# A change to a kernel

A Trainium2 kernel in raw Bass. Each change is traced through the code before it is run; then its result is given, and at the end why.

## The inputs

From the reference program:

~~~python
kernel_name = 'mk_pixart_seq_d2_seqx_r4_b3f794'
~~~

The reference program's inputs, by name, type and shape:

~~~text
x: float32 [2, 1024, 256]
cond_1024: float32 [2, 256]
ctx_1024: float32 [2, 154, 256]
L0_xcond_ln_gamma: float32 [256]
L0_xcond_ln_beta: float32 [256]
L0_xcond_Wq: float32 [256, 256]
L0_xcond_Wk: float32 [256, 256]
L0_xcond_Wv: float32 [256, 256]
L0_xcond_router_W: float32 [768, 3]
L0_xcond_router_b: float32 [3]
L0_xcond_e_w1: float32 [3, 768, 512]
L0_xcond_e_b1: float32 [3, 512]
L0_xcond_e_w2: float32 [3, 512, 256]
L0_xcond_e_b2: float32 [3, 256]
L0_xcond_gate_w1: float32 [768, 256]
L0_xcond_gate_b1: float32 [256]
L0_xcond_gate_w2: float32 [256, 256]
L0_xcond_gate_b2: float32 [256]
L0_xcond_out_w: float32 [256, 256]
L0_xcond_out_b: float32 [256]
L1_xcond_Wq: float32 [256, 256]
L1_xcond_bq: float32 [256]
L1_xcond_Wkv: float32 [256, 512]
L1_xcond_bkv: float32 [512]
L1_xcond_Wp: float32 [256, 256]
L1_xcond_bp: float32 [256]
L1_xcond_Wss_q: float32 [256, 512]
L1_xcond_bss_q: float32 [512]
L1_xcond_Wss_kv: float32 [256, 512]
L1_xcond_bss_kv: float32 [512]
~~~

## The kernel

This version passes the check below. Parts that the changes do not touch are left out, as marked.

~~~python
from contextlib import ExitStack
import concourse.bass as bass
from concourse import mybir
F32 = mybir.dt.float32
F32R = mybir.dt.float32r
ALU = mybir.AluOpType
ACT = mybir.ActivationFunctionType
AX = mybir.AxisListType
P = 128
BATCH, SEQ, D, CTX = 2, 1024, 256, 154
KC = D // P
TILE = 256
# ... lines 13 to 16 left out
EXPERTS, RH = 3, 512
ZCOLS = D + EXPERTS * RH
UCOLS = 256
NU = ZCOLS // UCOLS
HEADS, DH = 16, D // 16
PAIRS = HEADS // 2
GROUPS = HEADS // 4
PACKS = GROUPS // 2
STACK = 96
# ... lines 26 to 36 left out
LAST = NT - 1
NEXT = LAST - 1
# ... lines 39 to 41 left out
C_ID, C_HEAD, C_ROW, C_PAIR, C_GROUP, C_SIGN, C_LOW, C_SEL = 0, 128, 130, 134, 136, 141, 142, 143
C_VEC = 151
BCOLS = 16
# ... lines 45 to 51 left out
def shape_constants(np):
    c = np.zeros((P, NCONST), np.float32)
    row = np.arange(P)
# ... lines 55 to 69 left out
def packed(np, v):
# ... lines 71 to 78 left out
    hidden = np.concatenate([v["L0_xcond_gate_w1"]] + [v["L0_xcond_e_w1"][e] for e in range(EXPERTS)], axis=1)
# ... lines 80 to 93 left out
    proj = v["L1_xcond_Wp"].reshape(HEADS, DH, D)[heads].reshape(PACKS, 2, 4, DH, D).transpose(2, 1, 3, 0, 4)
# ... lines 95 to 98 left out
    bias = np.concatenate([v["L0_xcond_gate_b1"], v["L0_xcond_e_b1"].reshape(-1)])
# ... lines 100 to 106 left out
STEPS = {
# ... lines 108 to 164 left out
    "vector": {
        "setup": ["zero", "fill"],
# ... lines 167 to 184 left out
        "init": ["b"],
        "evac": ["o"],
        "res": ["u", "x"],
        "qn": ["var", "shift"],
        "qlow": ["x0", "x1"],
        "query": ["q0", "q1"],
        "most": ["s"],
        "row": ["l"],
        "dup": ["d"],
        "sums": ["r"],
        "out": ["o"],
        "outl": ["l"],
        "proj": ["o"],
        "last": ["o"],
    },
    "gpsimd": {
# ... lines 201 to 208 left out
        "low": ["n"],
        "h": ["l"],
        "qn": ["rstd"],
        "sel": ["s"],
        "zero": ["h", "l0", "l1"],
        "bias": ["x"],
        "sum": ["s"],
    },
}
DELAY = {
    "tensor": {
        "norm": 1.4, "qx": 0.31, "prob": 1.4, "keyx": 0.3, "qx_last": 0.2,
    },
    "scalar": {
        "cv": -4.9, "ck": 0.3, "fold": 0.1, "vw": 0.54, "vt": 0.3, "w2": 0.6, "keyx": 0.6, "norm": 1.9, "att": 0.7,
        "logit": 1.7, "z": 0.81, "h": 0.3, "gate": 0.4, "qx": 0.4, "query": 0.1, "row": -0.4, "score": 0.2,
# ... lines 225 to 227 left out
    "vector": {
        "fold": -0.6, "vw": 0.6, "vt": 0.6, "w2": 0.6, "att": 0.2, "route": 0.4, "logit": 1.6, "z": 1, "evac": 0.5,
        "query": 0, "most": 0.43, "row": 0.4, "proj": 2.5, "last": -0.2, "key": 0.6, "mod": 0.1, "bq": -0.3, "cb": 0,
# ... lines 231 to 233 left out
    "gpsimd": {
        "h": 0.6, "ln": 0.86, "qn": -0.2, "low": 0.9, "keyn": 1.2, "split": 2.1,
    },
    "sync": {
        "query": 13.4, "row": -3.6, "proj": 1.5, "last": -2.1, "key": -0.9, "place": 11.3, "query_last": 3.7,
# ... lines 239 to 241 left out
LOOP = 2 * NU
AGAIN = TPB - 1
FIRST = 5
PLAN = {
    "dup": (37.2, 49.2), "za": -0.4, "step": 1.99, "z": 0.38, "h": 1.5, "p": 3.3, "again": -6.4, "vw": -38.8,
    "ln": -5.7, "norm": 1.6, "low": 6.6, "att": 7.9, "prob": 9.1, "route": 12.3, "logit": 14.4, "res": 17.4,
    "qn": 18.4, "shift": 18.5, "xhat": 19.3, "qx": 19.54, "qlow": 20.1, "query": 20.7,
    "most": (22.11, 22.29, 23.89, 24.92, 26.01, 26.34, 27.35, 28.05), "row": (29.2, 30.6),
# ... lines 250 to 256 stand in the diff
        "most": (21.92, 23.13, 24.17, 24.59, 25.33, 27.11, 27.44, 28.14), "qlow": 19.3, "query": 19.9, "qn": 17.5,
        "h": 1.3, "qx": 18.7, "xhat": 18.2,
    },
    1: {
        "logit": 15.4, "z": 0.62, "ln": 0.2,
    },
    2: {
        "ln": 0.2,
# ... lines 265 to 268 left out
    5: {
        "value": (33.8, 34.8, 35.8, 35.81),
    },
    6: {
        "init": 6.5, "score": (30.5, 30.6, 30.6, 31.3, 31.4, 31.6, 31.9, 31.9, 31.9, 32.5, 32.6, 33),
        "raw": (34.4, 34.5), "proj": 47.7, "most": (21.9, 22, 24.8, 25.8, 26.5, 27.3, 27.4, 28),
        "value": (31.83, 31.84, 34.15, 34.75), "norm": 1.79, "stack": (16.3, 16.7, 21.5, 21.9),
    },
    7: {
        "route": 13.2, "most": (19.2, 19.2, 19.3, 19.4, 19.4, 19.6, 20.3, 20.5), "init": 5.6, "sums": (28.4, 36), "bias": 21,
# ... lines 279 to 285 stand in the diff
    "vw": (1.6, 3, 3.8, 4.5, 6.1, 7.7, 8.2), "vt": (0.8, 2, 2.9, 3.9, 7.1, 9.1, 10.7),
    "unit": (0.99, 2.23, 3.75, 4.08, 9.23, 9.4, 9.94), "w2": (7.4, 10.3, 11.1, 13, 14.2, 17.9), "norm": -0.3,
    "low": 1.7, "att": 2, "prob": 2.8, "route": 3.8, "logit": 4.75, "cb": 4.3, "bq": 12.2, "split": (8.74, 13.12),
    "keyn": (11.4, 12.5), "keyx": (12.4, 13.8), "key": (13.4, 17.8), "mod": (9.2, 9.6, 10.3, 10.6), "ck": 10.8,
    "fold": (0.6, 12), "late": (6.6, 14.9), "ln": -6.8, "silu": -0, "group": 1.1, "gsplit": 5.6, "setup2": -12,
    "bias1": -7.9,
    "fill": (120.23, 120.27, 120.77, 120.82, 121.09, 121.76, 121.98, 127.05, 127.63, 128.86, 129.54, 129.71, 131.45, 131.47),
    "sel": 114.7, "unstack": 105, "bias2": (26.4, 26.7), "zero": 102.7,
}
def parts_of(t):
    return 2 if t == LAST else 1
def schedule():
    table = []
    def place(slot, *keys):
        for key in keys:
            table.append((slot, key))
    def plan(t, name):
        return PLAN_OF.get(t, {}).get(name, PLAN[name])
    for name in ("setup", "load", "warm"):
        place(-9, (name, 0))
    place(0, ("cv", 0), ("ck", 0), ("cv", 1))
    for name in ("ln", "silu", "group", "gsplit", "setup2", "bias1", "cb", "bq"):
        place(SETUP[name], (name, 0))
    for u in range(NU):
        place(SETUP["unit"][u], ("unit", u))
        place(SETUP["vw"][u], ("vw", 0, u))
        place(SETUP["vt"][u], ("vt", u))
    for name in ("norm", "low", "att", "prob", "route", "logit"):
        place(SETUP[name], (name, 0))
    for u in range(1, NU):
        place(SETUP["w2"][u - 1], ("w2", u))
    place(SETUP["ck"], ("ck", 1))
    for i in range(MODS):
        place(SETUP["mod"][i], ("mod", i))
    for i in range(2):
        for name in ("late", "split", "keyn", "keyx", "key", "fold"):
            place(SETUP[name][i], (name, i))
    for name in ("zero", "sel", "unstack"):
        place(SETUP[name], (name, 0))
    for i in range(2):
        place(SETUP["bias2"][i], ("bias2", i))
    for i in range(FILLS):
        place(SETUP["fill"][i], ("fill", i))
    for t in range(NT):
        at = FIRST + LOOP * t
        for u in range(NU):
            begin = at + u * plan(t, "step")
            for name in ("za", "z", "h", "p"):
                place(begin + plan(t, name), (name, t, u))
            if u == 0:
                place(begin + plan(t, "p"), ("gate", t))
            elif u % 2 == 0:
                place(begin + plan(t, "p"), ("evac", t, u // 2))
            if t == AGAIN:
                place(begin + plan(t, "again"), ("again", u))
                place(begin + plan(t, "vw"), ("vw", 1, u))
        if t:
            for name in ("ln", "norm", "low", "att", "prob", "route", "logit"):
                place(at - LOOP + plan(t, name), (name, t))
        for name in ("res", "qn", "shift", "xhat", "qx", "qlow", "query"):
            place(at + plan(t, name), (name, t))
        if t >= PLAIN:
            place(at + plan(t, "init"), ("init", t))
        for r in range(GROUPS):
            place(at + plan(t, "stack")[r], ("stack", t, r))
        for c in range(PAIRS):
            place(at + plan(t, "most")[c], ("most", t, 2 * c), ("most", t, 2 * c + 1))
        for w in range(SCORES):
            place(at + plan(t, "score")[w], ("score", t, w))
        for g in range(GROUPS):
            place(at + plan(t, "value")[g], ("value", t, g))
        for h in range(2):
            place(at + plan(t, "raw")[h], ("raw", t, h))
        if t < LAST:
# ... lines 360 to 366 stand in the diff
            for i in range(2):
                place(at + plan(t, "last")[i], ("last", i))
        elif t + SLOTS < NT:
            place(at + plan(t, "reload"), ("reload", t))
    return table
def order(engine):
    delays = DELAY[engine]
    def delay(key):
        return delays.get(f"{key[0]}_last" if key[1] == LAST else key[0], delays.get(key[0], 0.0))
    placed = [(slot + delay(key), key) for slot, key in schedule()]
# ... lines 377 to 383 stand in the diff
    "init": lambda t: t - PLAIN,
    "evac": lambda t, j: EXPERTS * t + j - 1, "most": lambda t, u: NSUB * PAIRS * t + u,
    "score": lambda t, w: SCORES * t + w, "value": lambda t, g: GROUPS * t + g,
    "raw": lambda t, h: 2 * t + h,
}
def ring_users():
    users = [key for key in order("tensor") if key[0] in ("most", "row", "score") or key[0:2] == ("vw", 1)]
    return {key: (n % MRING, users[n - MRING] if n >= MRING else None) for n, key in enumerate(users)}
def build(nc, a, out):
    with ExitStack() as ctx:
        def sem(name):
            return ctx.enter_context(nc.semaphore(name))
# ... lines 396 to 400 left out
        S = psum("score_banks", [P, MRING, 512])
        V0 = psum("value_bank", [P, 512])
        def halves(bank):
            return bank.rearrange("p (k n) -> p k n", k=2)
        at = [(nc.sbuf_base + 63) // 64 * 64]
        def put(name, shape, dt=F32, offset=None):
# ... lines 407 to 409 left out
            o = at[0] if offset is None else offset
            if offset is None:
                at[0] += (size + 31) // 32 * 32
# ... lines 413 to 422 left out
        CN = put("constants", [P, NCONST])
# ... lines 424 to 430 left out
        weights_at = at[0]
# ... lines 432 to 436 left out
        experts_at = at[0]
# ... lines 438 to 448 left out
        keys_at = at[0]
# ... lines 450 to 454 left out
        columns_at = at[0]
# ... lines 456 to 458 left out
        BQ = put("query_bias", [P, KC, BATCH])
# ... lines 460 to 474 left out
        PR = put("router_probs", [P, 2, NSUB, EXPERTS])
# ... lines 476 to 514 left out
        GWR, CBF, CBH, _ = run(hidden_at, [("gate_out_raw", [P, KC, D], F32), ("second_bias_full", [P, D], F32),
                                           ("second_bias_high", [P, D], F32R)])
        BR, BRH, BRL, _ = run(high_at, [("hidden_bias", [ZCOLS // BCOLS, BCOLS], F32), ("hidden_bias_high", [ZCOLS // BCOLS, BCOLS], F32R),
# ... lines 518 to 527 left out
        SD, AH, AL, PK, _ = out_buffers(exps_at, "")
        SDL, AHL, ALL, PKL, _ = out_buffers(weights_at, "last_")
# ... lines 530 to 532 left out
        QSL, RAWL, spare = run(experts_at, [
# ... lines 534 to 538 left out
        NMS, SELT, SELB, after = run(weights_at + 2 * 4 * KC * ZCOLS + 4 * ZCOLS, [
            ("max_halves", [MROWS, 2, TILE], F32R), ("head_rows_of_tails", [MROWS, PAIRS // 2, P], F32R), ("head_rows", [MROWS, PAIRS], F32R)])
# ... lines 541 to 544 left out
        XH2, KX, K1, after = run(R1, [("x_hat2", [P, 2, D], F32), ("ctx_mod_T", [P, KC, 224], F32),
                                      ("keys1", [P, KC, KCOLS], F32)])
        keep = R1 + 3 * 4 * KC * TILE
        assert after <= keep
        KMH, KML, VTM, after = run(keep, [("keys1_high", [P, KC, 2, CTX], F32R), ("keys1_low", [P, KC, 2, CTX], F32R),
                                          ("tail_values", [P, D], F32)])
        assert after <= exps_at
        WPR = put("proj_w_raw", [P, PACKS, D], offset=exps_at)
        at[0] = max(end1, end2)
        setup_at = at[0]
        CXL = put("context_tokens", [P, BATCH, 2, D])
        QL = put("queries_low", [P, KC, TILE], F32R, offset=at[0])
        WQR = put("query_w_raw", [P, KC, D])
        XH1 = put("x_hat1", [P, NSUB, D], offset=R1 + 2 * 4 * KC * TILE)
        BP, NMH, NML, _ = run(setup_at, [("proj_bias", [P, D], F32), ("max_high", [HEADS, TILE], F32R),
                                         ("max_low", [HEADS, TILE], F32R)])
        bias_at = at[0]
        BV = put("value_bias_row", [P, D])
        PP = put("pair_rows", [KROWS, 2, CTX], F32R)
        BX = put("expert_bias", [P, 2, D], offset=bias_at)
        BX3 = put("expert_bias3", [P, D], offset=columns_at)
        steps_of = {}
        def step_sem(engine, stage):
            made = sem(f"{engine}_{stage}")
# ... lines 569 to 580 left out
        (vector_setup, vector_bias1, vector_fold, vector_vw, vector_vt, vector_w2, vector_cb, vector_silu,
         vector_group, vector_mod, vector_bq, vector_keyn, vector_key, vector_ln, vector_att, vector_prob,
         vector_route, vector_logit, vector_z, vector_init, vector_evac, vector_res, vector_qn, vector_qlow,
         vector_query, vector_most, vector_row, vector_dup, vector_sums, vector_out, vector_outl, vector_proj,
# ... lines 585 to 589 left out
        vector_results = sem("vector_results")
        small_loaded = sem("small_loaded")
        fold_loaded = [sem(f"fold{u}_loaded") for u in range(1, NU)]
        gate_w_loaded = sem("gate_w_loaded")
        first_loaded = [sem(f"first{i}_loaded") for i in range(3)]
        bias_placed = sem("bias_placed")
        x_loaded = [sem(f"x_slot{i}_loaded") for i in range(SLOTS)]
        unit_loaded = [sem(f"unit_ring{i}_loaded") for i in range(URING)]
        hidden_bias_loaded = sem("hidden_bias_loaded")
        out_w_loaded = sem("out_w_loaded")
        broadcasts_loaded = sem("broadcasts_loaded")
        modulation_w_loaded = sem("modulation_w_loaded")
        kv_w_loaded = sem("kv_w_loaded")
        context_tokens_loaded = sem("context_tokens_loaded")
        value_b_loaded = sem("value_b_loaded")
        query_w_loaded = sem("query_w_loaded")
        proj_w_loaded = sem("proj_w_loaded")
        again_loaded = [sem(f"again_ring{i}_loaded") for i in range(2)]
        keys_placed = [sem(f"keys{b}_placed") for b in range(BATCH)]
        pair_placed = [sem(f"query_pairs{r}_placed") for r in range(GROUPS)]
# ... lines 610 to 615 stand in the diff
                return INSTANCE[key[0]](*key[1:])
            return key[1]
        def upto(semaphore, key, step):
            names = steps_of[id(semaphore)]
            return instance(key) * len(names) + names.index(step) + 1
        ring_of = ring_users()
        class Count:
            n = 0
            def one(self):
                self.n += 1
                return 1
# ... lines 627 to 641 left out
        def raw(ap):
            return ap.bitcast(F32)
# ... lines 644 to 651 left out
        def out_tiles(t):
            if t < NEXT:
                return SD, AH, AL, PK
            return (SDN, AHN, ALN, PKN) if t == NEXT else (SDL, AHL, ALL, PKL)
        own_rows, other_rows = CN[:, C_HEAD:C_HEAD + 1], CN[:, C_HEAD + 1:C_HEAD + 2]
        def parity(ap, heads, o, dims):
            return ap.rearrange(heads, q=PACKS, o=2, **dims)[:, :, o]
        def raw_of(t):
            return RAWL if t == LAST else RAW
# ... lines 661 to 664 left out
        def proj_bank(t, s):
            if t == LAST:
                return Z[:, s, 0:D]
            return (H if t == NEXT else V0)[:, D * s:D * s + D]
# ... lines 669 to 672 left out
        def tail_bank(u):
            return (S[:, 2, :], O, V0)[u] if u < 3 else S[:, 2, :]
# ... lines 675 to 678 left out
        def _(sp):
# ... lines 680 to 687 left out
            def load(key):
# ... lines 689 to 696 left out
                for i, part in enumerate((BRH, BRL)):
                    for b in range(BATCH):
                        row = STACK + 2 + i
                        sp.dma_start(raw(VWD[row:row + 1, b, :]), raw(part[:, :])).then_inc(bias_placed, 16)
# ... lines 701 to 758 left out
            def row(key):
# ... lines 760 to 763 left out
                high, low, rows = row_source(t, h)
# ... lines 765 to 778 left out
            def proj(key):
# ... lines 780 to 793 left out
                    sp.wait_ge(tensor_key, upto(tensor_key, ("key", 1), "vt"))
                sp.dma_start(WS[:, u % 2, :, :], a["units"][u, :, KC:2 * KC, :]).then_inc(again_loaded[u % 2], 16)
            def reload(key):
# ... lines 797 to 804 left out
        def _(act):
# ... lines 806 to 850 left out
            def w2(key):
                u = key[1]
                act.wait_ge(tensor_w2, upto(tensor_w2, key, "m"))
                nc.scalar.mul(W2h[:, 2 * (u - 1):2 * u, :], halves(V0[:, :]), 0.25).then_inc(scalar_w2, 1)
            def split(key):
                high, full, loaded = ((WQh, WQR, query_w_loaded), (WPh, WPR, proj_w_loaded))[key[1]]
                act.wait_ge(loaded, 16)
                nc.scalar.copy(high[:, :, :], full[:, :, :]).then_inc(scalar_split, 1)
            def expert_bias(key):
                i = key[1]
                act.wait_ge(tensor_bias2, upto(tensor_bias2, key, "m"))
                if i:
                    nc.scalar.copy(BX3[:, :], V0[:, 0:D]).then_inc(scalar_bias2, 1)
# ... lines 864 to 866 left out
                nc.scalar.copy(BX[:, :, :], halves(V0[:, :])).then_inc(scalar_bias2, 1)
            def keyx(key):
# ... lines 869 to 873 left out
                for m in range(KC):
                    nc.scalar.activation(KX[:, m, 0:CTX], S[:, 0, 160 * m:160 * m + CTX], ACT.Identity,
                                         scale=MOD[:, 4 + m, b:b + 1], bias=MOD[:, 6 + m, b:b + 1])
                    nc.scalar.activation(KX[:, m, CTX:CTX + TAIL], S[:, 0, 160 * m + P:160 * m + CTX], ACT.Identity,
                                         scale=MOD[:, 4 + m, b:b + 1], bias=MOD[:, 6 + m, b:b + 1]).then_inc(scalar_keyx, 1)
            def norm(key):
                t = key[1]
                act.wait_ge(tensor_norm, upto(tensor_norm, key, "t"))
                if t:
                    act.wait_ge(gpsimd_low, upto(gpsimd_low, ("low", t - 1), "n"))
                for m in range(KC):
                    nc.scalar.activation(NXf[:, m, :], H[:, TILE * m:TILE * m + TILE], ACT.Identity, scale=GAM[:, m:m + 1],
                                         bias=BET[:, m:m + 1]).then_inc(scalar_norm, 1)
            def low(key):
# ... lines 888 to 905 left out
            def logit(key):
                t = key[1]
                act.wait_ge(vector_logit, upto(vector_logit, key, "s"))
                for s in range(NSUB):
                    last = nc.scalar.activation(PR[:, t % 2, s, :], LG[:, s, :], ACT.Exp, bias=RT[:, 0, s:s + 1],
                                                accum_out=RT[:, 1, s:s + 1])
                last.then_inc(scalar_logit, 1)
            def hidden(key):
# ... lines 914 to 918 left out
                elif g == 0:
# ... lines 920 to 923 left out
            def high(key):
# ... lines 925 to 936 left out
            def x_hat(key):
                t = key[1]
                act.wait_ge(vector_qn, upto(vector_qn, ("qn", t), "shift"))
# ... lines 940 to 945 left out
                for s in range(NSUB):
                    last = nc.scalar.activation(XH1[:, s, :], X[:, t % SLOTS, s, :], ACT.Identity, scale=RS1[:, s:s + 1],
                                                bias=SF1[:, s:s + 1])
                last.then_inc(scalar_xhat, 1)
            def qx(key):
# ... lines 951 to 953 left out
                for m in range(KC):
                    nc.scalar.mul(XQh[:, m, :], H[:, TILE * m:TILE * m + TILE], MOD[:, m, b:b + 1]).then_inc(scalar_qx, 1)
            def query(key):
# ... lines 957 to 964 left out
                for f in range(KC):
                    nc.scalar.activation(QH[:, f, :], H[:, TILE * f:TILE * f + TILE], ACT.Identity,
                                         bias=BQ[:, f, b:b + 1]).then_inc(scalar_query, 1)
            def row(key):
                t, h = key[1:]
                act.wait_ge(tensor_row, upto(tensor_row, key, "m"))
                high, _, rows = row_source(t, h)
                if t == LAST:
                    act.wait_ge(gpsimd_sel, upto(gpsimd_sel, ("sel", 0), "s"))
                elif t:
                    act.wait_ge(maxima_placed, 16 * 4 * t)
                nc.scalar.mul(high, S[0:rows, ring_of[key][0], 0:TILE], -1.0).then_inc(scalar_row, 1)
            def score(key):
                t, w = key[1:]
                if w >= ERING:
                    act.wait_ge(tensor_value, upto(tensor_value, ("value", t, (w - ERING) // 3), "v"))
                elif t == LAST:
                    act.wait_ge(tensor_value, upto(tensor_value, ("value", NEXT, GROUPS - 1), "v"))
                elif t:
                    act.wait_ge(tensor_proj, upto(tensor_proj, ("proj", t - 1), "o"))
                act.wait_ge(tensor_score, upto(tensor_score, key, "s"))
                nc.scalar.activation(E[:, w % ERING, :], S[:, ring_of[key][0], :], ACT.Exp).then_inc(scalar_score, 1)
            def raws(key):
                t, h = key[1:]
                act.wait_ge(tensor_value, upto(tensor_value, ("value", t, 2 * h + 1), "v"))
                if t == LAST:
                    act.wait_ge(tensor_p, upto(tensor_p, ("p", LAST, NU - 1), "p"))
# ... lines 992 to 997 stand in the diff
                g = packs_of(t, h)
                act.wait_ge(vector_out, upto(vector_out, key, "o"))
                nc.scalar.copy(out_tiles(t)[1][:, g, :], out_tiles(t)[3][:, g, :]).then_inc(scalar_out, 1)
            parts = {"setup": setup, "silu": silu, "cv": context_v, "ck": context_k, "fold": fold, "gsplit": gate_split, "unit": unit, "vw": context_w, "vt": context_tail,
                     "w2": w2, "split": split, "bias2": expert_bias, "keyx": keyx, "norm": norm, "low": low, "att": att, "route": route, "logit": logit,
                     "z": hidden, "h": high, "gate": gate, "xhat": x_hat, "qx": qx, "query": query, "row": row,
                     "score": score, "raw": raws, "out": outs}
            for key in order("scalar"):
# ... lines 1006 to 1008 left out
        def _(dve):
            v = nc.vector
            results = Count()
            def statistics(own_sem, key, chunks, stats, mean_var, source):
                for s, rows in chunks:
                    v.bn_stats(stats[0:rows, s, :], source(s)[0:rows, :]).then_inc(vector_results, results.one())
                dve.wait_ge(vector_results, results.n)
                for s, rows in chunks:
                    v.bn_aggr(mean_var[0:rows, s, :], stats[0:rows, s, :]).then_inc(vector_results, results.one())
                dve.wait_ge(vector_results, results.n)
                v.tensor_scalar(mean_var[:, :, 1], mean_var[:, :, 1], EPS, None, ALU.add).then_inc(own_sem, 1)
            tokens = [(s, P) for s in range(NSUB)]
            def split_low(dst, full, high):
                return v.tensor_tensor(dst, full, raw(high), ALU.subtract)
# ... lines 1023 to 1028 left out
            def hidden_bias(key):
                dve.wait_ge(hidden_bias_loaded, 16)
                v.tensor_copy(BRH[:, :], BR[:, :]).then_inc(vector_results, results.one())
                dve.wait_ge(vector_results, results.n)
                split_low(BRL[:, :], BR[:, :], BRH[:, :]).then_inc(vector_bias1, 1)
            def silu(key):
                dve.wait_ge(scalar_silu, upto(scalar_silu, key, "tc"))
                v.scalar_tensor_tensor(out=COT[:, :, :], in0=TC[:, :, :], scalar=1.0, in1=CO[:, :, :],
                                       op0=ALU.add, op1=ALU.mult).then_inc(vector_silu, 1)
            def groups(key):
# ... lines 1039 to 1044 left out
                v.tensor_scalar(scales, scales, 1.0, None, ALU.add)
# ... lines 1046 to 1049 left out
            def mod(key):
# ... lines 1051 to 1054 left out
                v.scalar_tensor_tensor(out=MOD[:, m, :], in0=S[:, i % 2, 0:2 * BATCH].rearrange("p (m b) -> p m b", m=2),
                                       scalar=0.5, in1=BSS[:, m].unsqueeze(2).to_broadcast([P, 2, BATCH]),
                                       op0=ALU.mult, op1=ALU.add).then_inc(vector_mod, 1)
            def query_bias(key):
# ... lines 1059 to 1062 left out
                v.tensor_tensor(BQ[:, :, :], S[:, 1, 0:KC * BATCH].rearrange("p (f b) -> p f b", f=KC),
                                BQ0[:, :].unsqueeze(2).to_broadcast([P, KC, BATCH]), ALU.add).then_inc(vector_bq, 1)
            def fold(key):
# ... lines 1066 to 1072 left out
                v.tensor_copy(VRF[0:STACK, 1, 0:EXPERTS], S[0:STACK, 0, 4:4 + EXPERTS]).then_inc(vector_results, results.one())
                dve.wait_ge(vector_results, results.n)
                v.tensor_copy(VRC[:, b, :, 0:4], VRF[:, :, :]).then_inc(vector_results, results.one())
                dve.wait_ge(vector_results, results.n)
                split_low(VRC[:, b, 0, 4:8], VRF[:, 0, :], VRC[:, b, 0, 0:4])
                split_low(VRC[64:STACK, b, 1, 0:4], VRF[64:STACK, 1, :], VRC[64:STACK, b, 1, 0:4]).then_inc(vector_fold, 1)
                v.tensor_tensor(RC[:, b, :], S[:, 0, 8:8 + EXPERTS], RB[:, :], ALU.add).then_inc(vector_fold, 1)
# ... lines 1080 to 1093 left out
            def w2(key):
                u = key[1]
                dve.wait_ge(scalar_w2, upto(scalar_w2, key, "h"))
                v.scalar_tensor_tensor(out=W2l[:, 2 * (u - 1):2 * u, :], in0=halves(V0[:, :]), scalar=0.25,
                                       in1=raw(W2h[:, 2 * (u - 1):2 * u, :]), op0=ALU.mult, op1=ALU.subtract).then_inc(vector_w2, 1)
            def bias_out(key):
# ... lines 1100 to 1103 left out
                last.then_inc(vector_results, results.one())
                dve.wait_ge(vector_results, results.n)
                v.tensor_copy(CBH[:, :], CBF[:, :]).then_inc(vector_results, results.one())
                dve.wait_ge(vector_results, results.n)
                v.scalar_tensor_tensor(out=CB[:, :], in0=raw(CBH[:, :]), scalar=CN[:, C_HEAD:C_HEAD + 1], in1=CBF[:, :],
                                       op0=ALU.mult, op1=ALU.subtract).then_inc(vector_cb, 1)
# ... lines 1110 to 1117 left out
            def pair_keys(key):
# ... lines 1119 to 1154 left out
                v.tensor_tensor(VTM[:, :], S[:, 2, D:2 * D], BV[:, :], ALU.add).then_inc(vector_results, results.one())
                dve.wait_ge(vector_results, results.n)
# ... lines 1157 to 1168 left out
            def att(key):
# ... lines 1170 to 1176 left out
                v.tensor_tensor(LG[:, :, :], bank[:, :, CTX:CTX + EXPERTS],
                                RC[:, b, :].unsqueeze(1).to_broadcast([P, NSUB, EXPERTS]), ALU.add).then_inc(vector_att, 1)
# ... lines 1179 to 1187 left out
            def logit(key):
# ... lines 1189 to 1192 left out
                v.tensor_tensor(LG[:, :, :], LG[:, :, :], parts_of[:, 1, :, 0:EXPERTS], ALU.add).then_inc(vector_results, results.one())
                dve.wait_ge(vector_results, results.n)
                v.tensor_tensor(LG[:, :, :], LG[:, :, :], parts_of[:, 0, :, 0:EXPERTS], ALU.add).then_inc(vector_logit, 1)
# ... lines 1196 to 1198 left out
                v.reciprocal(RT[:, 2, :], RT[:, 1, :]).then_inc(vector_results, results.one())
                dve.wait_ge(vector_results, results.n)
# ... lines 1201 to 1203 left out
            def hidden(key):
                t, u = key[1:]
                dve.wait_ge(scalar_z, upto(scalar_z, key, "t"))
                v.scalar_tensor_tensor(out=TB[:, ring(t, u), :], in0=TB[:, ring(t, u), :], scalar=1.0,
                                       in1=Z[:, hidden_bank(t, u), :], op0=ALU.add, op1=ALU.mult).then_inc(vector_z, 1)
            def init(key):
# ... lines 1210 to 1213 left out
                for e in range(EXPERTS):
                    if e:
                        dve.wait_ge(vector_results, results.n)
                    for s in range(NSUB):
                        p, bias = PR[:, t % 2, s, e:e + 1], BX[:, e, :] if e < 2 else BX3[:, :]
                        if e == 0:
                            last = v.tensor_scalar(ACC[:, s, :], bias, p, None, ALU.mult)
                        else:
                            last = v.scalar_tensor_tensor(out=ACC[:, s, :], in0=bias, scalar=p, in1=ACC[:, s, :],
                                                          op0=ALU.mult, op1=ALU.add)
                    if e < EXPERTS - 1:
                        last.then_inc(vector_results, results.one())
                last.then_inc(vector_init, 1)
            def evac(key):
                t, j = key[1:]
                dve.wait_ge(tensor_p, upto(tensor_p, ("p", t, 2 * j), "p"))
                if j == 1 and t >= PLAIN:
                    dve.wait_ge(vector_init, upto(vector_init, ("init", t), "b"))
                elif j == 1:
# ... lines 1233 to 1235 left out
                for s in range(NSUB):
                    bank, p = O[:, D * s:D * s + D], PR[:, t % 2, s, j - 1:j]
                    if j == 1 and t < PLAIN:
                        last = v.tensor_scalar(ACC[:, s, :], bank, p, None, ALU.mult)
                    else:
                        last = v.scalar_tensor_tensor(out=ACC[:, s, :], in0=bank, scalar=p, in1=ACC[:, s, :],
                                                      op0=ALU.mult, op1=ALU.add)
                last.then_inc(vector_evac, 1)
            def res(key):
# ... lines 1245 to 1247 left out
                v.scalar_tensor_tensor(out=ACC[:, :, :], in0=G[:, :, :], scalar=1.0, in1=ACC[:, :, :],
                                       op0=ALU.add, op1=ALU.mult).then_inc(vector_res, 1)
                dve.wait_ge(vector_res, upto(vector_res, key, "u"))
                v.tensor_tensor(X[:, t % SLOTS, :, :], ACC[:, :, :], X[:, t % SLOTS, :, :], ALU.add).then_inc(vector_res, 1)
            def qn(key):
# ... lines 1253 to 1255 left out
            def shift(key):
                t = key[1]
                dve.wait_ge(gpsimd_qn, upto(gpsimd_qn, ("qn", t), "rstd"))
                v.scalar_tensor_tensor(out=SF1[:, :], in0=MV1[:, :, 0], scalar=-1.0, in1=RS1[:, :],
                                       op0=ALU.mult, op1=ALU.mult).then_inc(vector_qn, 1)
            def qlow(key):
                t = key[1]
                b = t // TPB
                dve.wait_ge(scalar_qx, upto(scalar_qx, ("qx", t), "x1"))
                for m in range(KC):
                    v.scalar_tensor_tensor(out=XQl[:, m, :], in0=H[:, TILE * m:TILE * m + TILE], scalar=MOD[:, m, b:b + 1],
                                           in1=raw(XQh[:, m, :]), op0=ALU.mult, op1=ALU.subtract).then_inc(vector_qlow, 1)
            def query(key):
# ... lines 1269 to 1271 left out
                for f in range(KC):
                    v.scalar_tensor_tensor(out=QL[:, f, :], in0=H[:, TILE * f:TILE * f + TILE], scalar=BQ[:, f, b:b + 1],
                                           in1=raw(QH[:, f, :]), op0=ALU.add, op1=ALU.subtract).then_inc(vector_query, 1)
            def most(key):
# ... lines 1276 to 1278 left out
                first, step = (c, PAIRS) if t < LAST else (8 * (c // 4) + c % 4, 4)
                v.tensor_reduce(MX[:, s, first:first + step + 1:step], S[:, ring_of[key][0], 0:2 * CTX].rearrange("p (j n) -> p j n", j=2),
                                AX.X, ALU.max).then_inc(vector_most, 1)
            def row(key):
                t, h = key[1:]
                high, low, rows = row_source(t, h)
                dve.wait_ge(scalar_row, upto(scalar_row, key, "h"))
                v.scalar_tensor_tensor(out=low, in0=S[0:rows, ring_of[key][0], 0:TILE], scalar=-1.0, in1=raw(high),
                                       op0=ALU.mult, op1=ALU.subtract).then_inc(vector_row, 1)
# ... lines 1288 to 1294 stand in the diff
                    dve.wait_ge(gpsimd_sum, upto(gpsimd_sum, ("sum", t), "s"))
# ... lines 1296 to 1304 stand in the diff
                g = packs_of(t, h)
                packed = out_tiles(t)[3][:, g, :]
                both = raw_of(t)[:, :, :].rearrange("p (q o) n -> p q o n", o=2)[:, g]
                dve.wait_ge(scalar_raw, upto(scalar_raw, ("raw", t, 1 if t < LAST else h), "v"))
                if t == NEXT:
                    dve.wait_ge(tensor_z, upto(tensor_z, ("z", LAST, NU - 1), "z"))
                v.tensor_scalar(packed, both[:, :, 0, :], own_rows, None, ALU.mult).then_inc(vector_results, results.one())
                dve.wait_ge(vector_results, results.n)
                v.scalar_tensor_tensor(out=packed, in0=both[:, :, 1, :], scalar=other_rows, in1=packed,
                                       op0=ALU.mult, op1=ALU.add).then_inc(vector_dup, 1)
            def outs(key):
                t, h = key[1:]
# ... lines 1317 to 1323 stand in the diff
                dve.wait_ge(vector_results, results.n)
                v.tensor_tensor(packed[:, g, :], packed[:, g, :], spread[:, g, :], ALU.mult).then_inc(vector_out, 1)
            def outs_low(key):
                t, h = key[1:]
                g = packs_of(t, h)
                _, high, low_, packed = out_tiles(t)
                dve.wait_ge(scalar_out, upto(scalar_out, key, "h"))
                split_low(low_[:, g, :], packed[:, g, :], high[:, g, :]).then_inc(vector_outl, 1)
            def last_add(key):
                i = key[1]
                dve.wait_ge(tensor_last, upto(tensor_last, key, "o"))
                dve.wait_ge(gpsimd_bias, upto(gpsimd_bias, ("bias", LAST), "x"))
                v.tensor_tensor(X[:, LAST % SLOTS, i, :], X[:, LAST % SLOTS, i, :], proj_bank(LAST, i),
                                ALU.add).then_inc(vector_last, 1)
            def proj(key):
                t = key[1]
                dve.wait_ge(tensor_proj, upto(tensor_proj, key, "o"))
                dve.wait_ge(gpsimd_bias, upto(gpsimd_bias, key, "x"))
                v.tensor_tensor(X[:, t % SLOTS, :, :], X[:, t % SLOTS, :, :], halves((H if t == NEXT else V0)[:, :]), ALU.add).then_inc(vector_proj, 1)
            parts = {"setup": setup, "bias1": hidden_bias, "silu": silu, "group": groups, "fold": fold,
                     "vw": context_w, "vt": context_tail, "w2": w2, "cb": bias_out, "mod": mod, "bq": query_bias, "keyn": keyn, "key": pair_keys, "ln": ln,
                     "att": att, "prob": prob, "route": route, "logit": logit, "z": hidden, "init": init, "evac": evac,
                     "res": res, "qn": qn, "shift": shift, "qlow": qlow, "query": query, "most": most, "row": row, "dup": dup, "outl": outs_low, "sums": sums,
                     "out": outs, "proj": proj, "last": last_add}
# ... lines 1348 to 1351 left out
        def _(pool):
# ... lines 1353 to 1371 left out
            def unit(key):
                u = key[1]
                pool.wait_ge(scalar_unit, upto(scalar_unit, key, "h"))
                nc.gpsimd.tensor_tensor(WNl[:, :, unit_columns(u)], U[:, u % URING, 0:KC, :],
                                        raw(WNh[:, :, unit_columns(u)]), ALU.subtract).then_inc(gpsimd_unit, 1)
            def gate_split(key):
                pool.wait_ge(scalar_gsplit, upto(scalar_gsplit, key, "h"))
                nc.gpsimd.tensor_tensor(GWl[:, :, :], GWR[:, :, :], raw(GWh[:, :, :]), ALU.subtract).then_inc(gpsimd_gsplit, 1)
            def keyn(key):
# ... lines 1381 to 1389 left out
                for s, rows in ((0, P), (1, TAIL)):
                    last = nc.gpsimd.tensor_scalar(XH2[0:rows, s, :], CXL[0:rows, b, s, :], MV2[0:rows, s, 0:1], RS2[0:rows, s:s + 1],
                                                   ALU.subtract, ALU.mult)
# ... lines 1393 to 1395 left out
            def qn(key):
                rstd(key, vector_qn, gpsimd_qn, RS1[:, :], MV1[:, :, 1])
            def zeros(key):
# ... lines 1399 to 1405 left out
                pool.wait_ge(gpsimd_low, upto(gpsimd_low, ("low", LAST), "n"))
                p.memset(raw(LKL[1][:, :, :]), 0.0).then_inc(gpsimd_zero, 1)
            def select(key):
# ... lines 1409 to 1417 left out
            def low(key):
                t = key[1]
                pool.wait_ge(scalar_low, upto(scalar_low, key, "n"))
                nc.gpsimd.tensor_tensor(NXl[:, t % 2, :, :], NXf[:, :, :], raw(NXh[:, t % 2, :, :]), ALU.subtract).then_inc(gpsimd_low, 1)
            def hidden(key):
# ... lines 1423 to 1427 left out
                nc.gpsimd.tensor_tensor(SL[:, ring(t, u), :], TB[:, ring(t, u), :], raw(SH[:, ring(t, u), :]),
                                        ALU.subtract).then_inc(gpsimd_h, 1)
            def norm(key):
# ... lines 1431 to 1436 left out
                for s in range(NSUB):
                    last = nc.gpsimd.tensor_scalar(XH0[:, s, :], X[:, t % SLOTS, s, :], MV0[:, s, 0:1], RS0[:, s:s + 1],
                                                   ALU.subtract, ALU.mult)
                last.then_inc(gpsimd_norm, 1)
            def prob(key):
# ... lines 1442 to 1448 left out
                nc.gpsimd.tensor_tensor(PB[:, :, 0:P], EB[:, :, 0:P], scale.to_broadcast([P, NSUB, P]), ALU.mult)
                nc.gpsimd.tensor_tensor(PB[:, :, P:P + STACK].rearrange("p s (j n) -> p s j n", j=3)[:, :, :, 0:TAIL],
                                        EB[:, :, P:CTX].unsqueeze(2).to_broadcast([P, NSUB, 3, TAIL]),
                                        scale.unsqueeze(3).to_broadcast([P, NSUB, 3, TAIL]), ALU.mult).then_inc(gpsimd_prob, 1)
            def split(key):
                low_, full, high = ((WQl, WQR, WQh), (WPl, WPR, WPh))[key[1]]
                pool.wait_ge(scalar_split, upto(scalar_split, key, "h"))
                nc.gpsimd.tensor_tensor(low_[:, :, :], full[:, :, :], raw(high[:, :, :]), ALU.subtract).then_inc(gpsimd_split, 1)
            def projection_bias(key):
# ... lines 1458 to 1461 left out
                x = X[:, t % SLOTS, :, :]
                nc.gpsimd.tensor_tensor(x, x, BP[:, :].unsqueeze(1).to_broadcast([P, NSUB, D]), ALU.add).then_inc(gpsimd_bias, 1)
            def sums(key):
                t = key[1]
                pool.wait_ge(scalar_raw, upto(scalar_raw, ("raw", t, 1), "v"))
                if t:
                    pool.wait_ge(vector_out, upto(vector_out, ("out", t - 1, 0), "o"))
                if t == NEXT:
# ... lines 1470 to 1477 stand in the diff
        @block.tensor
        def _(pe):
            mm = nc.tensor.matmul
            def exact(out_, left, right, start, stop, skip=False):
                (lh, ll), (rh, rl) = left, right
                mm(out_, lh, rh, start=start, stop=False, skip_group_check=skip)
                mm(out_, ll, rh, start=False, stop=False, skip_group_check=skip)
                return mm(out_, lh, rl, start=False, stop=stop, skip_group_check=skip)
# ... lines 1486 to 1494 left out
            def warm_up(key):
                pe.wait_ge(vector_setup, upto(vector_setup, ("setup", 0), "zero"))
                for _ in range(WARM):
# ... lines 1498 to 1527 left out
            def context_w(key):
# ... lines 1529 to 1533 left out
                else:
# ... lines 1535 to 1537 left out
                    elif u == 1:
# ... lines 1539 to 1543 left out
            def context_tail(key):
# ... lines 1545 to 1548 left out
                elif u == 0:
# ... lines 1550 to 1571 left out
            def bias_out(key):
# ... lines 1573 to 1575 left out
                plain(V0[:, 0:D], [(B2G[:, k, :], OW[:, k, :]) for k in range(KC)]).then_inc(tensor_cb, 1)
# ... lines 1577 to 1683 left out
            def hidden_first(key):
                t, u = key[1:]
                g = NU * t + u
                if u == 0:
                    pe.wait_ge(gpsimd_low, upto(gpsimd_low, ("low", t), "n"))
# ... lines 1689 to 1703 left out
            def hidden(key):
# ... lines 1705 to 1734 left out
            def qx(key):
# ... lines 1736 to 1747 left out
            def query(key):
                t = key[1]
                pe.wait_ge(vector_qlow, upto(vector_qlow, ("qlow", t), "x1"))
# ... lines 1751 to 1771 left out
            def most(key):
# ... lines 1773 to 1779 left out
                elif s == 0 and c % 2 == 0:
# ... lines 1781 to 1793 left out
            def row(key):
# ... lines 1795 to 1801 left out
            def score(key):
# ... lines 1803 to 1805 left out
                if t == LAST:
                    if w % (SCORES // 2) == 0:
                        pe.wait_ge(vector_row, upto(vector_row, ("row", LAST, w // (SCORES // 2)), "l"))
                    if i == 0:
                        pe.wait_ge(pair_placed[g], 16 * 3 * (t + 1))
                elif w == 0:
# ... lines 1812 to 1826 left out
            def value(key):
# ... lines 1828 to 1830 left out
                if g == 0:
                    if t == LAST:
                        pe.wait_ge(scalar_raw, upto(scalar_raw, ("raw", NEXT, 1), "v"))
                    elif t:
                        pe.wait_ge(vector_proj, upto(vector_proj, ("proj", t - 1), "o"))
                    else:
                        pe.wait_ge(scalar_bias2, upto(scalar_bias2, ("bias2", 1), "b"))
                elif g == 2:
                    pe.wait_ge(scalar_raw, upto(scalar_raw, ("raw", t, 0), "v"))
                w = 3 * g
                for i in range(4):
                    mm(V0[32 * i:32 * i + 32, TILE * (g % 2):TILE * (g % 2) + TILE], VA[b][:, 4 * g + i, :],
                       E[:, (w + i // 2) % ERING, TILE * (i % 2):TILE * (i % 2) + TILE], start=True, stop=False)
                for i in range(4):
                    last = mm(V0[32 * i:32 * i + 32, TILE * (g % 2):TILE * (g % 2) + TILE], VT[b][:, 4 * g + i, :],
                              E[:, (w + 2) % ERING, TILE * (i // 2):TILE * (i // 2) + TILE], start=False, stop=True)
                last.then_inc(tensor_value, 1)
            def proj_part(t, s, packs):
                _, high, low_, _ = out_tiles(t)
                c = slice(P * s, P * s + P)
                for p in packs:
                    last = exact(proj_bank(t, s), (high[:, p, c], low_[:, p, c]), (WPh[:, p, :], WPl[:, p, :]), p == 0, p == PACKS - 1)
# ... lines 1853 to 1860 stand in the diff
                    pe.wait_ge(gpsimd_split, upto(gpsimd_split, ("split", 1), "l"))
                for s in range(NSUB):
                    last = proj_part(t, s, range(PACKS))
                last.then_inc(tensor_proj, 1)
            def lead(key):
                t = key[1]
                pe.wait_ge(vector_outl, upto(vector_outl, ("outl", t, 0), "l"))
                for s in range(NSUB):
                    proj_part(t, s, range(1))
            def last_proj(key):
                s = key[1]
                if s == 0:
                    pe.wait_ge(vector_outl, upto(vector_outl, ("outl", LAST, 1), "l"))
                proj_part(LAST, s, range(1, PACKS)).then_inc(tensor_last, 1)
            def fill(key):
                if key[1] == 0:
                    pe.wait_ge(vector_evac, upto(vector_evac, ("evac", LAST, EXPERTS), "o"))
                for _ in range(4):
                    mm(O[:, 0:TILE], WPh[:, 0, 0:P], WPh[:, 0, :], start=True, stop=True)
            parts = {"warm": warm_up, "fill": fill, "cv": context_v, "ck": context_k, "fold": fold, "vw": context_w, "vt": context_tail, "w2": w2, "cb": bias_out, "mod": mod, "bq": query_bias,
                     "keyx": keyx, "key": pair_keys, "bias2": expert_bias, "norm": norm, "att": att, "prob": prob, "logit": logit,
                     "za": hidden_first, "z": hidden, "p": second, "qx": qx, "query": query, "most": most, "row": row,
                     "score": score, "value": value, "proj": proj, "lead": lead, "last": last_proj}
# ... lines 1884 to 1886 left out
def kernel(**inputs):
# ... lines 1888 to 1892 left out
    for name, value in packed(np, inputs).items():
        arrays[name] = np.ascontiguousarray(value)
# ... lines 1895 to 1898 left out
    return r.results[0]["out"]
~~~

## The check

Each version is built for the chip and then run in the instruction-level simulator with its race detector on. The run must end, and the outputs must be finite and agree with the reference within bounds. A version can fail by a data race, a semaphore race, a deadlock, NaN or inf, wrong values, a read of memory that it has not written, or a refusal by the build. The simulator fills memory that was never written with NaN and refuses most reads of bytes that still belong to an earlier tile.

## Change 1, to the kernel above

~~~diff
--- before.py
+++ after.py
@@ -250,7 +250,7 @@
     "stack": (15.3, 16.8, 20.9, 23.1),
     "score": (32, 32.1, 32.1, 32.7, 33.5, 33.7, 34.2, 34.3, 34.3, 35.4, 35.5, 35.6),
     "value": (33.88, 34.18, 35.92, 35.93), "raw": (35.5, 36.9), "sum": 36.4, "sums": (38.1, 47.7),
-    "out": (38.34, 56.69), "outl": (43.37, 97.85), "bias": 26.2, "proj": 43.6, "last": (16, 59.3), "reload": 45.3, "init": 5.2,
+    "out": (38.34, 56.69), "nextl": (43.37,), "pack": (0, 33.5), "outl": (43.37, 97.85), "bias": 26.2, "proj": 43.6, "last": (16, 59.3), "reload": 45.3, "init": 5.2,
 }
 PLAN_OF = {
     0: {
@@ -279,7 +279,7 @@
         "za": -0.73, "score": (22.06, 22.59, 22.73, 23.07, 23.16, 23.16, 23.63, 23.73, 24.03, 24.23, 24.34, 24.54),
         "outl": (33.4, 33.8), "row": (19.96, 21.53), "h": 1.2, "p": 3.5, "last": (39.5, 39.7), "query": 18.06,
         "xhat": 17.7, "value": (23.2, 23.5, 24.7, 25.8), "proj": 38, "logit": 14.9, "out": (27.3, 33.2),
-        "raw": (23.1, 28.7), "qlow": 18, "qx": 17.62, "dup": (24.9, 28.7), "step": 1.96,
+        "raw": (23.1, 29), "qlow": 18, "qx": 17.62, "dup": (24.9, 28.7), "step": 1.96,
     },
 }
 SETUP = {
@@ -360,7 +360,12 @@
             place(at + plan(t, "sum"), ("sum", t))
         for h in range(parts_of(t)):
             for name in ("row", "dup", "sums", "out", "outl"):
-                place(at + plan(t, name)[h], (name, t, h))
+                here = name
+                if name == "dup" and (t, h) == (LAST, 1):
+                    here = "pack"
+                elif name == "outl" and t == NEXT:
+                    here = "nextl"
+                place(at + plan(t, here)[h], (here, t, h))
         place(at + plan(t, "bias"), ("bias", t))
         place(at + plan(t, "proj"), ("proj" if t < LAST else "lead", t))
         if t == LAST:
@@ -377,7 +382,7 @@
     placed.sort(key=lambda item: item[0])
     return [key for _, key in placed]
 INSTANCE = {
-    "row": lambda t, h: t + h, "sums": lambda t, h: t + h, "dup": lambda t, h: t + h, "out": lambda t, h: t + h, "outl": lambda t, h: t + h,
+    "row": lambda t, h: t + h, "sums": lambda t, h: t + h, "dup": lambda t, h: t + h, "out": lambda t, h: t + h, "outl": lambda t, h: t + h - (t > NEXT),
     "lead": lambda t: 0,
     "vw": lambda b, u: NU * b + u, "w2": lambda u: u - 1,
     "z": lambda t, u: NU * t + u, "h": lambda t, u: NU * t + u, "p": lambda t, u: NU * t + u,
@@ -610,6 +615,9 @@
         maxima_placed = sem("maxima_placed")
         last_keys_placed = sem("last_keys_placed")
         proj_b_loaded = sem("proj_b_loaded")
+        next_low_made = sem("next_low_made")
+        last_joined = sem("last_joined")
+        last_packed = sem("last_packed")
         stored = sem("stored")
         def instance(key):
             if key[0] in INSTANCE:
@@ -992,6 +1000,11 @@
                 elif t:
                     act.wait_ge(vector_dup, upto(vector_dup, ("dup", t - 1, 0), "d"))
                     act.wait_ge(gpsimd_sum, upto(gpsimd_sum, ("sum", t - 1), "s"))
+                if (t, h) == (LAST, 1):
+                    act.wait_ge(last_joined, 1)
+                    nc.scalar.mul(RAWL[:, 2, :], V0[:, 0:TILE], own_rows)
+                    nc.scalar.mul(RAWL[:, 3, :], V0[:, TILE:2 * TILE], other_rows).then_inc(scalar_raw, 1)
+                    return
                 nc.scalar.copy(raw_of(t)[:, 2 * h:2 * h + 2, :], halves(V0[:, :])).then_inc(scalar_raw, 1)
             def outs(key):
                 t, h = key[1:]
@@ -1288,7 +1301,10 @@
             def sums(key):
                 t, h = key[1:]
                 total = sums_of(t, h)
-                if t == LAST:
+                if t == LAST and h:
+                    dve.wait_ge(tensor_value, upto(tensor_value, ("value", t, 2 * h + 1), "v"))
+                    even, odd = V0[:, 0:TILE], V0[:, TILE:2 * TILE]
+                elif t == LAST:
                     dve.wait_ge(scalar_raw, upto(scalar_raw, ("raw", t, h), "v"))
                     even, odd = RAWL[:, 2 * h, :], RAWL[:, 2 * h + 1, :]
                 else:
@@ -1296,9 +1312,13 @@
                     even, odd = (out_tiles(t)[0][:, o, :] for o in range(2))
                 v.tensor_scalar(total[:, :], even, other_rows, None, ALU.mult).then_inc(vector_results, results.one())
                 dve.wait_ge(vector_results, results.n)
-                v.scalar_tensor_tensor(out=total[:, :], in0=odd, scalar=own_rows, in1=total[:, :],
-                                       op0=ALU.mult, op1=ALU.add).then_inc(vector_results, results.one())
-                dve.wait_ge(vector_results, results.n)
+                last = v.scalar_tensor_tensor(out=total[:, :], in0=odd, scalar=own_rows, in1=total[:, :], op0=ALU.mult, op1=ALU.add)
+                if t == LAST and h:
+                    last.then_inc(last_joined, 1)
+                    dve.wait_ge(last_joined, 1)
+                else:
+                    last.then_inc(vector_results, results.one())
+                    dve.wait_ge(vector_results, results.n)
                 v.reciprocal(total[:, :], total[:, :]).then_inc(vector_sums, 1)
             def dup(key):
                 t, h = key[1:]
@@ -1317,7 +1337,10 @@
                 g = packs_of(t, h)
                 spread, _, _, packed = out_tiles(t)
                 dve.wait_ge(vector_sums, upto(vector_sums, key, "r"))
-                dve.wait_ge(vector_dup, upto(vector_dup, key, "d"))
+                if t == LAST and h:
+                    dve.wait_ge(last_packed, 1)
+                else:
+                    dve.wait_ge(vector_dup, upto(vector_dup, key, "d"))
                 for i in range(g.start, g.stop):
                     v.stream_shuffle(spread[:, i, :], sums_of(t, h)[:, :], [sum_row(2 * i)] * DH + [sum_row(2 * i + 1)] * DH).then_inc(
                         vector_results, results.one())
@@ -1470,8 +1493,16 @@
                     pool.wait_ge(tensor_z, upto(tensor_z, ("z", LAST, NU - 1), "z"))
                 both = out_tiles(t)[0]
                 nc.gpsimd.tensor_tensor(both[:, :, :], RAW[:, 0:2, :], RAW[:, 2:4, :], ALU.add).then_inc(gpsimd_sum, 1)
+            def last_pack(key):
+                pool.wait_ge(scalar_raw, upto(scalar_raw, ("raw", LAST, 1), "v"))
+                nc.gpsimd.tensor_tensor(PKL[:, 1, :], RAWL[:, 2, :], RAWL[:, 3, :], ALU.add).then_inc(last_packed, 1)
+            def next_low(key):
+                pool.wait_ge(scalar_out, upto(scalar_out, ("out", NEXT, 0), "h"))
+                _, high, low_, packed = out_tiles(NEXT)
+                nc.gpsimd.tensor_tensor(low_[:, :, :], packed[:, :, :], raw(high[:, :, :]), ALU.subtract).then_inc(next_low_made, 1)
             parts = {"setup2": setup_values, "gsplit": gate_split, "unit": unit, "split": split, "keyn": keyn, "ln": ln, "norm": norm, "prob": prob,
-                     "low": low, "h": hidden, "qn": qn, "zero": zeros, "sel": select, "bias": projection_bias, "sum": sums}
+                     "low": low, "h": hidden, "qn": qn, "zero": zeros, "sel": select, "bias": projection_bias, "sum": sums,
+                     "pack": last_pack, "nextl": next_low}
             for key in order("gpsimd"):
                 if key[0] in parts:
                     parts[key[0]](key)
@@ -1853,8 +1884,10 @@
                 return last
             def proj(key):
                 t = key[1]
-                pe.wait_ge(vector_outl, upto(vector_outl, ("outl", t, 0), "l"))
-                if t == NEXT:
+                if t < NEXT:
+                    pe.wait_ge(vector_outl, upto(vector_outl, ("outl", t, 0), "l"))
+                else:
+                    pe.wait_ge(next_low_made, 1)
                     pe.wait_ge(scalar_query, upto(scalar_query, ("query", LAST), "q1"))
                     pe.wait_ge(vector_query, upto(vector_query, ("query", LAST), "q1"))
                 if t == 0:
~~~

### Trace

1. Hunks in order.
   - PLAN gains `"nextl": (43.37,)` and `"pack": (0, 33.5)`; the last tile's second "raw" slot moves from 28.7 to 29.
   - `schedule()` renames ("dup", LAST, 1) to "pack" and ("outl", NEXT, 0) to "nextl".
   - INSTANCE "outl" subtracts 1 for t > NEXT.
   - Semaphores `next_low_made`, `last_joined` and `last_packed` are new.
   - ScalarE `raws` for (LAST, 1) scales V0 into RAWL[:, 2] and RAWL[:, 3] after `last_joined`.
   - VectorE `sums` for (LAST, 1) reads V0 directly and signals `last_joined`.
   - VectorE `outs` for (LAST, 1) waits on `last_packed`.
   - GpSimd gains `last_pack` (writes PKL[:, 1]) and `next_low` (writes ALN).
   - TensorE `proj` for NEXT waits on `next_low_made`.

2. Constants. ZCOLS = 256 + 3·512 = 1792, so NU = 7 and LOOP = 14. Tiles of 256 rows over 2·1024 give NT = 8, LAST = 7, NEXT = 6, with bases 103 and 89. "pack" indexes `[1]`, giving 136.5; "nextl" has one entry, and `parts_of(6)` is 1, so index 0 suffices. Neither name is in VectorE's `parts`; both are in GpSimd's.

3. Does the outl count stay right? Increments now come from t = 0..5 (six), then (7,0), then (7,1). `upto` gives t = 0: 1; t = 5: 6; (7,0): 7+0−1+1 = 7; (7,1): 8. `lead` waits for 7 and `last_proj` for 8. A wait on ("outl", NEXT, 0) would ask for 7 and be late, but `proj` makes that wait only for `t < NEXT`. Among printed lines the count agrees.

4. Does the dup count stay right? VectorE now does t = 0..6 and (7,0): eight increments. ScalarE's `("dup", t - 1, 0)` is used for t up to 6. `outs` for (7,0) waits for 8. For (7,1) the old target 9 would never arrive, but the new branch waits on `last_packed` ≥ 1. Closed.

5. Does scalar_raw still reach 16 for (7,1)? The index is 2·7+1, so the target is 16. The branch attaches one increment to the second `mul` and returns before the old copy. The first `mul` has no increment; ScalarE is strict FIFO by the Trainium skill's PSUM page, so the second's completion follows the first. Readers of this value are now `last_pack` only, and it reads both rows after it.

6. Is the arithmetic the same? Formerly packed = own·RAWL[2] + other·RAWL[3], from `"p (q o) n -> p q o n"` at q = 1. ScalarE now writes own·V0[:, 0:256] and other·V0[:, 256:512], and GpSimd adds them into PKL[:, 1, :]. The sums keep even·other + odd·own, with even and odd being the same V0 halves that were formerly copied. Values agree. A per-partition AP multiplier on `nc.scalar.mul` is the form `qx` uses.

7. PSUM bank V0: can VectorE and ScalarE collide? The skill's PSUM page makes two engines on one bank and quadrant an error, reads included. VectorE waits for value (7,3). It does `tensor_scalar` from V0, waits on `vector_results`, then does `scalar_tensor_tensor` from V0 carrying `last.then_inc(last_joined, 1)`. ScalarE begins its two reads only after `act.wait_ge(last_joined, 1)`. The earlier ScalarE read, raw (7,0), precedes value g = 2 through `pe.wait_ge(scalar_raw, ...("raw", t, 0))`, hence precedes VectorE's read. Later TensorE writes go elsewhere: proj(NEXT) to H, lead and last_proj to Z, fill to O. Each VectorE instruction has one tensor input in PSUM. No collision.

8. Does `total` lose a dependency by dropping the raw wait? That wait carried ScalarE's wait for p(7,6). Value (7,3) sits at 103+25.8 and p(7,6) near 103+6·1.96+3.5 on TensorE; matmuls finish in program order, so value's increment covers it. Also sums(7,0) had already waited for raw(7,0), which itself has the p wait. The reciprocal waits on `last_joined`, ordering it after the writer of `total`. The removed `results.one()` is removed with its wait, so that count remains consistent.

9. Can `last_joined` form a cycle? ScalarE raw(7,1) now waits for VectorE sums(7,1). The danger is a VectorE item ahead of sums(7,1) needing a ScalarE item behind raw(7,1). Candidates: outl(7,0), needing ScalarE out(7,0), and out(NEXT) feeding nextl. Base slots on ScalarE: out(NEXT) 127.34, out(7,0) 130.3, raw(7,1) 132; both outs come ahead, and the move from 28.7 to 29 widens that gap. The `raw`, `out` and `sums` delays are in omitted lines; sums at 36 must already be shifted below out(7,1) at 33.2 relative to it, since out needs sums on the same queue. The printed lines show no cycle but cannot rule one out.

10. GpSimd queue: sum(NEXT) at 125.4, nextl at 132.37, pack at 136.5. nextl needs ScalarE out(NEXT), which needs VectorE out(NEXT), which needs sum(NEXT) and dup(NEXT), none of which needs nextl. Pack needs raw(7,1). TensorE proj(NEXT) needs nextl, and VectorE proj(NEXT) follows it. If VectorE proj(NEXT) stood ahead of sums(7,1), its chain would still run through nextl, not pack. No cycle.

11. `next_low` memory: it reads PKN and AHN, writes ALN. It waits for scalar_out(NEXT); ScalarE waited for vector_out(NEXT), so PKN is final and AHN written. VectorE dup(NEXT) waited for z(7,6), which releases earlier weight reads in an overlaid region. That chain reaches GpSimd. TensorE reads AHN and ALN after `next_low_made`, which also covers AHN transitively. The N buffers are used for one tile, so no second writer appears. All operands are SBUF; an F32R destination of a GpSimd subtract is the form `low` uses.

12. `last_pack` memory: PKL lies in the weights region. Its GpSimd writer waits for raw(7,1), and ScalarE waited for p(7,6) before that, which follows all z of the last tile. VectorE dup(7,0) writes PKL[:, 0], disjoint. VectorE out(7,1) multiplies PKL[:, 1] in place after `last_packed`; ScalarE out(7,1) follows vector_out. Closed.

13. Weighing: counts, values, the V0 hand-over and both buffer moves close. The riskiest new access is ScalarE's second read of V0 beside VectorE's, closed by `act.wait_ge(last_joined, 1)`. The remaining risk is a queue cycle through that wait, decided by omitted delays, with base slots favouring no cycle. The forecast is a pass.

Verdict before the run: it passes the check (chance of passing: 82 in 100).

### Result

The version failed with a data race.

~~~text
RaceCondition: Single-core race (core 0)
READ(last_outs_packed_144) without proper synchronization with prior op WRITE(last_outs_packed_144) which is DVE instruction #716, but this READ is only synchronized with DVE instructions through #715.
Prior Instruction I-3009 : DVE TensorTensor wait:S[vector_results]>=150 out=[dt.float32@last_outs_packed_144_set+256:[[512, 128], [1, 256]]] in=[dt.float32@last_outs_packed_144_set+256:[[512, 128], [1, 256]], dt.float32@last_sums_spread_141_set+256:[[512, 128], [1, 256]]] op=AluOpType.mult  update:S[vector_out]++1
Current Instruction I-3013 : DVE TensorTensor wait:S[scalar_out]>=8 out=[dt.float32r@last_outs_low_143_set+256:[[512, 128], [1, 256]]] in=[dt.float32@last_outs_packed_144_set+256:[[512, 128], [1, 256]], dt.float32@last_outs_high_142_set+256:[[512, 128], [1, 256]]] op=AluOpType.subtract  update:S[vector_outl]++1
~~~

## Trying a fix

Current instruction I-3013, the subtract updating `vector_outl`, is VectorE's outl(7,1). It waits for `scalar_out` at 8 and reads columns 256 on of last_outs_packed_144; I-3009, out(7,1), instruction #716, writes them. `outs_low` computes that target as `upto(scalar_out, key, "h")`, but `key` is an outl key, so the change's `- (t > NEXT)` also lowers it: 7+1-1+1 = 8. ScalarE still runs every out, so 8 is out(7,0) and out(7,1) is 9. Only count 9 follows ScalarE's wait for `vector_out` at 9, hence #716. outl(7,0) asks for 7 instead of 8 by the same slip. The target must be counted in out's instances. Removing the subtraction would leave the targets of `vector_outl` one too high, so the wait line is the place. It mends both halves.

~~~diff
--- before.py
+++ after.py
@@ -1351,5 +1351,5 @@
                 g = packs_of(t, h)
                 _, high, low_, packed = out_tiles(t)
-                dve.wait_ge(scalar_out, upto(scalar_out, key, "h"))
+                dve.wait_ge(scalar_out, upto(scalar_out, ("out", t, h), "h"))
                 split_low(low_[:, g, :], packed[:, g, :], high[:, g, :]).then_inc(vector_outl, 1)
             def last_add(key):
~~~

outl(7,0) now waits for 8 and outl(7,1) for 9, so each follows its own ScalarE copy and, through it, VectorE's product. Tiles 0 to 5 keep their targets, and `vector_outl` keeps its counts. The two longer waits are those of the version before the change. What remains is a queue cycle or a second race that the first one hid, around `last_joined` or the moved stages; the printed waits show neither. Chance of passing: 90 in 100.

The patched version passed the check.

The run confirms the repair; the patched version was not run on a chip. The patch cures the fault: each outl half again waits for its own ScalarE copy. It adds no order beyond what the kernel had before the change, and gives up no part of the change. The mending of outl(7,0) was not tested alone, so its need is not proven.

## Why change 1 failed

The rule is in the code: a wait must number the instances of the semaphore that it waits on, while `instance` goes by the key alone. Before the change the lambdas of "out" and "outl" were both `t + h`, and that equality protected `outs_low`.

A chip could be harmed: the subtract also reads `high`, whose ScalarE write the short count does not cover.

The trace in hindsight. Step 3's counts for `vector_outl` hold, but "Among printed lines the count agrees." does not clear the changed lambda. The step recounted only waits on `vector_outl`, as if the lambda numbered that semaphore alone. Putting (7,1) into the printed wait of `outs_low` would have shown the mismatch. Step 4 made the comparable check for `outs`, whose key meets `vector_dup`; step 3 did not repeat it for outl.

Step 12 stopped one line short: "ScalarE out(7,1) follows vector_out. Closed." It never followed PKL[:, 1] to its next VectorE reader, `split_low`.

Step 13's "counts, values, the V0 hand-over and both buffer moves close" falls for the counts and for the PKL move; the V0 hand-over and the ALN move of step 11 hold. Its claim that the remaining risk is a queue cycle, and its forecast of a pass, fall too. The cycle left open in step 9 did not occur: the patched version keeps the same queue order and ran to its end.

To carry over. When a change renumbers one key's instances, evaluate every wait that takes that key, including waits on other engines' semaphores which relied on the two numberings being equal.
